# A change to a kernel

A Trainium2 kernel in Tile. Each change is traced through the code before it is run; then its result is given, and at the end why.

## The kernel

This version passes the check below. Parts that the changes do not touch are left out, as marked.

~~~python
from contextlib import ExitStack
import numpy as np
import concourse.bacc as bacc
import concourse.bass as bass
import concourse.tile as tile
from concourse import mybir
from concourse._compat import with_exitstack
from concourse.bass_utils import run_bass_kernel_spmd
from concourse.masks import make_identity
F32 = mybir.dt.float32
I32 = mybir.dt.int32
AF = mybir.ActivationFunctionType
ALU = mybir.AluOpType
AX = mybir.AxisListType
PSUM = bass.MemoryType.PSUM
P = 128
S = 1024
F = 512
FC = F // P
NT = S // P
GH, GD, NG, NL = 16, 32, 20, 11
GHC = P // GD
GCH = GH // GHC
NEG = 9000000000000000.0
H, D = 16, 64
INNER = H * D
MLP = 2048
MC = MLP // P
NGRP = 4
EPS = 1e-05
# ... lines 31 to 57 left out
):
    nc = tc.nc
    B = cond.shape[0]
    NTA = B * NT
    KV = B * NG
    def row(ap):
        return ap.unsqueeze(0)
    def evac(k, o, i):
        if k % 2 == 0:
            nc.scalar.copy(o, i)
        else:
            nc.vector.tensor_copy(o, i)
    cst = ctx.enter_context(tc.tile_pool(name="cst", bufs=1))
    ident = cst.tile([P, P], F32, name="ident")
    make_identity(nc, ident)
    eps = cst.tile([P, 1], F32, name="eps")
    nc.vector.memset(eps, EPS)
    def one_hot(k, b):
        return ident[32 * k : 32 * k + B, 32 * k + b : 32 * k + b + 1].to_broadcast([B, P])
    N_VEC = FC + 2 * FC + 2 * FC + MC + 6 * FC
    V_SELF, V_K, V_Q, V_1, V_MOD = 0, FC, 3 * FC, 5 * FC, 5 * FC + MC
    vecs = cst.tile([P, N_VEC], F32, name="vecs")
    modT = cst.tile([P, 4 * FC, B], F32, name="modT")
    SH_A, SC_A, SH_M, SC_M = 0, FC, 2 * FC, 3 * FC
    gates = cst.tile([P, F], F32, name="gates")
    mv1 = cst.tile([P, NTA, 2], F32, name="mv1")
    mv2 = cst.tile([P, NTA, 2], F32, name="mv2")
    rs1 = cst.tile([P, NTA], F32, name="rs1")
    rs2 = cst.tile([P, NTA], F32, name="rs2")
    def statistics(xt, mv, pool):
        st = pool.tile([P, 6], F32, name="st", tag="st", bufs=2)
        nc.vector.bn_stats(st, xt)
        nc.vector.bn_aggr(mv, st)
    def rstd(rs, mv, a, b):
        nc.scalar.activation(rs[:, a:b], mv[:, a:b, 1], AF.Sqrt, bias=eps)
        nc.vector.reciprocal(rs[:, a:b], rs[:, a:b])
    def spread(k, b, pg):
        nc.tensor.matmul(pg, lhsT=one_hot(k, b), rhs=gates[32 * k : 32 * k + B, :], start=True, stop=True)
        return pg
    x1d = [tc.dram_tile([P, F], F32, name=f"x1d{i}") for i in range(NTA)]
    x2d = [tc.dram_tile([P, F], F32, name=f"x2d{i}") for i in range(NTA)]
    with ExitStack() as gctx:
        KC0 = GH * 2 * NG // P
        HF = GH * NG
        gp = gctx.enter_context(tc.tile_pool(name="gp", bufs=1))
        kp = gp.tile([P, B, FC, 2 * HF], F32, name="kp")
        qbB = gp.tile([P, B, 2 * HF], F32, name="qbB")
        vb = gp.tile([P, B, KC0, P], F32, name="vb")
        qrB = gp.tile([P, B, F], F32, name="qrB")
        bsB = gp.tile([P, F], F32, name="bsB")
        wx = gp.tile([P, FC, F], F32, name="wx")
        scT = gp.tile([P, FC, 32], F32, name="scT")
        wb = gp.tile([P, NL], F32, name="wb")
        bb = gp.tile([P, 1], F32, name="bb")
        bmB = gp.tile([P, F], F32, name="bmB")
        boB = gp.tile([P, F], F32, name="boB")
        with ExitStack() as sctx:
            sp = sctx.enter_context(tc.tile_pool(name="sp", bufs=1))
            sps = sctx.enter_context(tc.tile_pool(name="sps", bufs=4, space=PSUM))
            mps = sctx.enter_context(tc.tile_pool(name="mps", bufs=2, space=PSUM))
            vcq = sp.tile([KV, 2 * F], F32, name="vcq")
            cnd = sp.tile([B, F], F32, name="cnd")
# ... lines 120 to 124 left out
            wq_in = sp.tile([P, FC, F], F32, name="wq_in")
            for t, src in ((wx, w_selfT[:F]), (wq_in, w_selfT[F:])):
                nc.sync.dma_start(t, src.rearrange("(c p) f -> p c f", p=P))
            rows = sp.tile([N_VEC, P], F32, name="rows")
# ... lines 129 to 137 left out
            for d in range(2):
                for src in (gwkT, gwq, gwoT):
                    t = sp.tile([P, FC, F], F32, name=f"w{d}", tag=f"w{len(ws)}")
                    nc.sync.dma_start(t, src[d].rearrange("(c p) f -> p c f", p=P))
                    ws.append(t)
            gboB = sp.tile([KV, 2, F], F32, name="gboB")
# ... lines 144 to 148 left out
            pv = sps.tile([P, F], F32, name="pv", tag="s")
            nc.tensor.transpose(pv[:, :N_VEC], rows, ident[:N_VEC, :N_VEC])
            nc.vector.tensor_copy(vecs, pv[:, :N_VEC])
            silu = sp.tile([B, F], F32, name="silu")
            nc.scalar.activation(silu, cnd, AF.Silu)
            condT = sp.tile([P, FC, B], F32, name="condT")
            nc.vector.memset(scT, 0.0)
            for t, src in ((condT, cnd), (scT[:, :, :B], silu)):
                pc = sps.tile([P, FC, B], F32, name="pc", tag="s")
# ... lines 158 to 160 left out
            pq = sps.tile([P, F], F32, name="pq", tag="s")
# ... lines 162 to 165 left out
            qrows = sp.tile([B, F], F32, name="qrows")
            nc.vector.tensor_copy(qrows, pq[:B])
            for b in range(B):
                pr = sps.tile([P, F], F32, name="pr", tag="s")
                nc.tensor.matmul(pr, lhsT=one_hot(0, b), rhs=qrows, start=True, stop=True)
                evac(b, qrB[:, b, :], pr)
            nz = sp.tile([KV, 1], F32, name="nz")
# ... lines 173 to 175 left out
            vcqT = sp.tile([P, 2 * FC, KV], F32, name="vcqT")
            for h in range(2):
                pt = sps.tile([P, FC, P], F32, name="pt", tag="s")
# ... lines 179 to 182 left out
            sfT = sp.tile([P, FC, KV], F32, name="sfT")
            for c in range(FC):
                pf = sps.tile([P, F], F32, name="pf", tag="s")
# ... lines 186 to 197 left out
            spr = sp.tile([KV, B, 2, GH, 2, NG], F32, name="spr")
# ... lines 199 to 205 left out
            own = sp.tile([P, KC0, GHC, GD], F32, name="own")
# ... lines 207 to 220 left out
            for d in range(2):
                wk, wq, wo = ws[3 * d : 3 * d + 3]
                pk = sps.tile([P, GCH, KV], F32, name="pk", tag="s")
# ... lines 224 to 232 left out
                po = sps.tile([P, F], F32, name="pvr", tag="s")
# ... lines 234 to 237 left out
                v = sp.tile([KV, F], F32, name="vrow", tag="vrow", bufs=2)
                nc.vector.tensor_tensor(v, po[:KV], gboB[:, d, :], ALU.add)
                vrow.append(v)
                kh = sp.tile([P, GCH, KV], F32, name="kh", tag="kh", bufs=2)
# ... lines 242 to 247 left out
                kbd = sp.tile([P, GCH, B, GHC, NG], F32, name="kbd", tag="kbd", bufs=2)
# ... lines 249 to 254 left out
                def placed(t, c):
                    return t.rearrange("p b (h d m) -> p b h d m", d=2, m=NG)[:, :, c * GHC : (c + 1) * GHC, d, :]
                for c in range(GCH):
                    flat = kbd[:, c].rearrange("p b h m -> p (b h m)")
                    for f in range(FC):
                        pw = sps.tile([P, B, GHC, NG], F32, name="pw", tag="s")
# ... lines 261 to 268 left out
                    pb = sps.tile([P, B, GHC, NG], F32, name="pb", tag="s")
# ... lines 270 to 277 left out
            for b in range(B):
                pv2 = mps.tile([P, KC0, P], F32, name="pv2", tag="m")
# ... lines 280 to 289 left out
        rp = ctx.enter_context(tc.tile_pool(name="rp", bufs=1, side="right", reuse_waits="tile"))
        qp = ctx.enter_context(tc.tile_pool(name="qp", bufs=1, side="right", reuse_waits="tile"))
        VB = 4
        xl, hT, wqk, wv, qT, kT, w1g, part = {}, {}, {}, {}, {}, {}, {}, {}
        NORM = ((x1d, mv1, rs1, SH_A, SC_A), (x2d, mv2, rs2, SH_M, SC_M))
        def norm_load(st, k):
            for i in range(k * VB, (k + 1) * VB):
                t = rp.tile([P, F], F32, name="xl", tag="xl", bufs=VB)
                nc.sync.dma_start(t, NORM[st][0][i])
                xl[st, i] = t
        def norm_row(st, i):
            _, mv, rs, _, _ = NORM[st]
            nc.vector.tensor_scalar(
                xl[st, i], xl[st, i], mv[:, i, 0:1], rs[:, i : i + 1], ALU.subtract, ALU.mult
            )
        def norm_rows(st, k):
            for i in range(k * VB, (k + 1) * VB):
                norm_row(st, i)
        def norm_T(st, k, c, bank, on_act=True):
# ... lines 309 to 312 left out
            elif c == 0:
                hT[st, k] = rp.tile([P, FC, VB * P], F32, name="hT", tag="hT", bufs=2)
# ... lines 315 to 324 left out
        def load_w(held, key, tag, src, cols):
            t = rp.tile([P, FC, 2, P], F32, name=tag, tag=tag, bufs=1 if tag == "wv" else 2)
            for k, col in enumerate(cols):
                nc.sync.dma_start(t[:, :, k, :], src[:, col : col + P].rearrange("(c p) f -> p c f", p=P))
            held[key] = t
        def load_qk(b, gp):
            load_w(wqk, (b, gp), "wqk", w_qkv, (gp * P, INNER + gp * P))
        def load_v(b, g):
            col = 2 * INNER + g * 2 * P
            load_w(wv, (b, g), "wv", w_qkv, (col, col + P))
        def load_w1(i, tag):
            load_w(w1g, i, tag, w1, (i * P, MLP // 2 + i * P))
        def mm_qk(b, gp, k, n, half, bank):
            held = (qT, kT)[k]
            if (b, gp) not in held:
                held[b, gp] = qp.tile([P, S], F32, name="qk"[k] + "T", tag="qk"[k] + "T", bufs=2)
# ... lines 341 to 357 left out
        HB = F // 2
        def sums_a(e, o, a11, a12, a21, a22):
            e.tensor_tensor(o[0], a21, a22, ALU.add)
            e.tensor_tensor(o[1], o[0], a11, ALU.subtract)
            e.tensor_tensor(a21, a11, a21, ALU.subtract)
            e.tensor_tensor(o[2], a12, o[1], ALU.subtract)
        def sums_b(e, o, b11, b12, b21, b22):
            e.tensor_tensor(o[0], b12, b11, ALU.subtract)
            e.tensor_tensor(o[1], b22, o[0], ALU.subtract)
            e.tensor_tensor(b12, b22, b12, ALU.subtract)
            e.tensor_tensor(o[2], b21, o[1], ALU.subtract)
        def seven(get, short, lhs, rhs, nk, room, done, nq=2, view=lambda t: t):
# ... lines 370 to 372 left out
            def product(t, which, fresh=False):
                for q in range(nq):
                    for k in range(nk):
                        nc.tensor.matmul(
                            t[:, q * width : (q + 1) * width],
                            lhsT=lhs(which, q, k),
                            rhs=rhs(which, q, k),
                            start=(fresh and q == 0 and k == 0),
                            stop=(k == nk - 1),
                            skip_group_check=True,
                        )
            def keep_c():
                s5.append(short())
                nc.scalar.copy(s5[0], c)
            def start_d():
                nc.vector.tensor_tensor(d, b, s5[0], ALU.add)
            def last():
                s6 = room()
                nc.vector.tensor_tensor(s6, view(b), view(s5[0]), ALU.add)
                done(1, 1, s6)
            return {
                "a": (lambda: product(a, 0, True), lambda: nc.scalar.copy(b, a)),
                "c": (lambda: product(c, 4, True), keep_c),
                "b": (lambda: product(b, 5), start_d),
                "a2": (lambda: product(a, 1), lambda: done(0, 0, a)),
                "b2": (lambda: product(b, 6), last),
                "d": (lambda: product(d, 2), lambda: done(0, 1, d)),
                "b3": (lambda: product(b, 3), lambda: done(1, 0, b)),
            }
        def with_four(**kw):
            parts = seven(**kw)
            def step(n):
                for f in parts[n]:
                    f()
            return [lambda n=n: step(n) for n in ("a", "c", "b", "a2", "b2", "d", "b3")]
        later = []
        def with_two(**kw):
            parts = seven(**kw)
            def step(names, order):
                for n in names:
                    parts[n][0]()
                later.extend(parts[n][1] for n in order)
            return [
                lambda names=names, order=order: step(names, order)
                for names, order in (("ca", "ca"), (("b", "a2"), ("a2", "b")), (("b2", "d"), ("b2", "d")), (("b3",), ("b3",)))
            ]
        ex, tx = {}, {}
        PIECE = {0: (0, 0), 1: (0, 1), 3: (1, 1), 6: (1, 0)}
        SUM_A, SUM_B = {4: 0, 5: 1, 2: 2}, {4: 0, 5: 1, 3: 2}
        def weight_sums(e, key, w, home):
            ex[key] = home()
            o = [ex[key][:, k * HB : (k + 1) * HB].rearrange("p (c f) -> p c f", c=2) for k in range(3)]
            sums_a(e, o, w[:, :2, 0, :], w[:, 2:, 0, :], w[:, :2, 1, :], w[:, 2:, 1, :])
        def of_weights(key, w, which, c):
            if which in SUM_A:
                at = SUM_A[which] * HB + c * P
                return ex[key][:, at : at + P]
            h, f = PIECE[which]
            return w[:, 2 * f + c, h, :]
        def row_sums(b):
            tx[b] = xp.tile([P, 6, F], F32, name="tx", tag="tx")
# ... lines 434 to 436 left out
            def one():
                nc.vector.tensor_tensor(o[0], b12, b11, ALU.subtract)
                nc.vector.tensor_tensor(o[1], b22, o[0], ALU.subtract)
            def two(k, e=nc.gpsimd):
                if k == 0:
                    e.tensor_tensor(b12, b22, b12, ALU.subtract)
                else:
                    e.tensor_tensor(o[2], b21, o[1], ALU.subtract)
            return one, two
        def of_rows(b, which, c):
            if which in SUM_B:
                return tx[b][:, 2 * SUM_B[which] + c, :]
            f, r = {0: (0, 0), 1: (1, 0), 2: (1, 1), 6: (0, 1)}[which]
            return hT[0, 2 * b + r][:, 2 * f + c, :]
        hs, hx = {}, {}
        def mlp_rows():
            h = hT[1, 0]
            if "mlp" not in tx:
                tx["mlp"] = xp.tile([P, 6, F], F32, name="tx", tag="tx")
            o = [tx["mlp"][:, k, :].rearrange("p (c r) -> p c r", c=2) for k in range(3)]
            sums_b(nc.gpsimd, o, h[:, :2, :HB], h[:, :2, HB:], h[:, 2:, :HB], h[:, 2:, HB:])
        def mlp_weights(e, i, home):
            weight_sums(e, i, w1g[i], home)
        def up_lhs(p):
            return lambda which, q, c: of_weights(2 * p + q, w1g[2 * p + q], which, c)
        def up_rhs(which, q, c):
            if which in SUM_B:
                return tx["mlp"][:, SUM_B[which], c * HB : (c + 1) * HB]
            f, r = {0: (0, 0), 1: (1, 0), 2: (1, 1), 6: (0, 1)}[which]
            return hT[1, 0][:, 2 * f + c, r * HB : (r + 1) * HB]
        def hidden(p, i, j):
            k = 2 * (2 * j + i)
            return hs[p][:, k : k + 2, :].rearrange("p q r -> p (q r)")
        def gelu(p, i, j, t):
            o = hidden(p, i, j)
            for q in (1, 0):
                m = i * MC // 2 + 2 * p + q
                cols = slice(q * HB, (q + 1) * HB)
                nc.scalar.activation(o[:, cols], t[:, cols], AF.Gelu, bias=vecs[:, V_1 + m : V_1 + m + 1])
        def up_sums(p):
            h = [hs[p][:, 2 * k : 2 * k + 2, :] for k in range(4)]
            sums_a(nc.vector, [hx[p][:, k] for k in range(3)], *h)
        ctx.enter_context(tc.manual_schedule())
        wp = gctx.enter_context(tc.tile_pool(name="wp", bufs=2, reuse_waits="tile"))
        ps = gctx.enter_context(tc.tile_pool(name="ps", bufs=1, space=PSUM))
        xs, adjs, xT, nzs, pfs, pas, sf, sfT2, msk, wts, att_t, softs = ({} for _ in range(12))
        def g_load(i):
            xs[i] = wp.tile([P, F], F32, name="xs", tag="xs", bufs=7)
            nc.sync.dma_start(xs[i], x[i * P : (i + 1) * P, :])
            adjs[i] = wp.tile([P, 2, NG * NL], I32, name="a", tag="a", bufs=2)
            for d in range(2):
                nc.sync.dma_start(adjs[i][:, d, :], adj[d, i * P : (i + 1) * P, :])
        def g_sum(i):
            nzs[i] = wp.tile([P, 1], F32, name="nz", tag="nz", bufs=4)
            junk = wp.tile([P, F], F32, name="junk", tag="junk", bufs=1)
            nc.scalar.activation(junk, xs[i], AF.Copy, accum_out=nzs[i])
        def opened(t):
            nc.tensor.matmul(t, lhsT=ident, rhs=wx[:, 0, : t.shape[-1]], start=True, stop=True)
        def g_start(i):
            pfs[i] = ps.tile([P, F], F32, name="pf", tag="pf", bufs=2)
            if i < 2:
                opened(pfs[i])
            nz = nzs.pop(i)
            nc.vector.tensor_scalar(nz, nz, 0.0, None, ALU.not_equal)
            nc.vector.scalar_tensor_tensor(pfs[i], qrB[:, i // NT, :], nz, bsB, ALU.mult, ALU.add)
        def g_startscores(i):
            pas[i] = ps.tile([P, 2, F], F32, name="pa", tag="pa")
            if i == 0:
                for n in range(2):
                    opened(pas[i][:, n, :])
            nc.scalar.copy(pas[i][:, :, :HF], qbB[:, i // NT, :].rearrange("p (n k) -> p n k", n=2))
        def g_xT(i):
            pt = ps.tile([P, FC, P], F32, name="pt", tag="tr")
            for c in range(FC):
                nc.tensor.transpose(pt[:, c, :], xs[i][:, c * P : (c + 1) * P], ident)
            xT[i] = wp.tile([P, FC, P], F32, name="xT", tag="xT")
            nc.scalar.copy(xT[i], pt)
        def g_self(i):
            for c in range(FC):
                nc.tensor.matmul(
                    pfs[i], lhsT=xT[i][:, c, :], rhs=wx[:, c, :], start=False, stop=(c == FC - 1),
                    skip_group_check=True,
                )
            del xT[i]
        def g_selfout(i):
            sf[i] = wp.tile([P, F], F32, name="sf", tag="sf", bufs=4)
            nc.scalar.copy(sf[i], pfs.pop(i))
        def g_selfT(i):
            pt = ps.tile([P, FC, P], F32, name="pt2", tag="tr")
            for c in range(FC):
                nc.tensor.transpose(pt[:, c, :], sf[i][:, c * P : (c + 1) * P], ident)
            sfT2[i] = wp.tile([P, FC, P], F32, name="sfT2", tag="sfT2", bufs=1)
            nc.scalar.copy(sfT2[i], pt)
        def g_mask1(i):
            af = wp.tile([P, 2 * NG, NL], F32, name="af", tag="af", bufs=1)
            nc.gpsimd.tensor_copy(af.rearrange("p m l -> p (m l)"), adjs.pop(i).rearrange("p d k -> p (d k)"))
            ab = wp.tile([P, 2 * NG, NL], F32, name="ab", tag="ab", bufs=1)
            nc.gpsimd.tensor_tensor(ab, af, wb.unsqueeze(1).to_broadcast([P, 2 * NG, NL]), ALU.mult)
            msk[i] = af, ab
        def g_mask2(i):
            af, ab = msk[i]
            on, add, mul = (wp.tile([P, 2 * NG], F32, name=n, tag=n) for n in ("on", "add", "mul"))
            nc.vector.tensor_reduce(on, af, axis=AX.X, op=ALU.add)
            nc.vector.tensor_reduce(add, ab, axis=AX.X, op=ALU.add)
            nc.vector.tensor_scalar(mul, on, 0.0, float(1.0 / np.sqrt(GD)), ALU.is_gt, ALU.mult)
            nc.vector.tensor_scalar(on, on, 0.0, -NEG, ALU.is_le, ALU.mult)
            nc.vector.scalar_tensor_tensor(add, add, bb, on, ALU.add, ALU.add)
            msk[i] = mul, add
# ... lines 545 to 557 left out
        def g_soft1(i):
            t = wp.tile([P, GH, 2 * NG], F32, name="t", tag="t", bufs=1)
            half = [P, 2, GH // 2, 2 * NG]
            nc.vector.tensor_tensor(
                t.rearrange("p (n h) k -> p n h k", n=2),
                pas.pop(i)[:, :, :HF].rearrange("p n (h k) -> p n h k", k=2 * NG),
                msk[i][0].unsqueeze(1).unsqueeze(1).to_broadcast(half),
                ALU.mult,
            )
            softs[i] = t
        def g_soft2(i):
            t = softs[i]
            nc.gpsimd.tensor_tensor(t, t, msk.pop(i)[1].unsqueeze(1).to_broadcast([P, GH, 2 * NG]), ALU.add)
        flat = [P, 2 * GH, NG]
        def g_soft3(i):
            mx = wp.tile([P, 2 * GH], F32, name="mx", tag="mx")
            tm = softs[i].rearrange("p h (d m) -> p (h d) m", d=2)
            nc.vector.tensor_reduce(mx, tm, axis=AX.X, op=ALU.max)
            nc.vector.tensor_tensor(tm, tm, mx.unsqueeze(2).to_broadcast(flat), ALU.subtract)
        def g_soft4(i):
            nc.scalar.activation(softs[i], softs[i], AF.Exp)
        def g_soft5(i):
            sm = wp.tile([P, 2 * GH], F32, name="sm2", tag="sm2")
            tm = softs.pop(i).rearrange("p h (d m) -> p (h d) m", d=2)
            nc.vector.tensor_reduce(sm, tm, axis=AX.X, op=ALU.add)
            nc.vector.reciprocal(sm, sm)
            wts[i] = wp.tile([P, 2 * GH, NG], F32, name="wts", tag="wts", bufs=1)
            nc.gpsimd.tensor_tensor(wts[i], tm, sm.unsqueeze(2).to_broadcast(flat), ALU.mult)
        def g_weightsT(i):
            att_t[i] = wp.tile([P, KC0, P], F32, name="wT", tag="wT", bufs=1)
            w = wts.pop(i).rearrange("p h m -> p (h m)")
            pt = ps.tile([P, KC0, P], F32, name="pt3", tag="wt")
            for k in range(KC0):
                nc.tensor.transpose(pt[:, k, :], w[:, k * P : (k + 1) * P], ident)
            nc.scalar.copy(att_t[i], pt)
        pos = {}
        def g_startattend(i):
            pos[i] = ps.tile([P, F], F32, name="po", tag="po")
            if i == 0:
                opened(pos[i])
            nc.scalar.copy(pos[i], sf.pop(i))
        def g_attend(i):
            for k in range(KC0):
                at = k * 3 * GD
                nc.tensor.matmul(
                    pos[i][:, at : at + P],
                    lhsT=att_t[i][:, k, :],
                    rhs=vb[:, i // NT, k, :],
                    start=False,
                    stop=(k == KC0 - 1),
                    skip_group_check=True,
                )
            del att_t[i]
        def g_rows(i):
            nc.vector.scalar_tensor_tensor(xs[i], pos.pop(i), 0.0, xs[i], ALU.max, ALU.add)
            nc.sync.dma_start(x1d[i], xs[i])
        mods = {}
        CW = F // 2
        def g_modload(r):
            kind, half = divmod(r, 2)
            if r == 2:
                for k, (at, bias) in enumerate(((2 * F, b_out), (5 * F, b2))):
                    nc.sync.dma_start(bmB[64 * k : 64 * (k + 1)], row(b_mod[at : at + F]).broadcast_to([64, F]))
                    nc.sync.dma_start(boB[64 * k + 32 : 64 * k + 64], row(bias).broadcast_to([32, F]))
            mods[r] = wp.tile([P, FC, 4, CW], F32, name="wm", tag="wm", bufs=1)
            for k, blk in enumerate(((0, 1, 3, 4), (2, 5))[kind]):
                at = blk * F + half * CW
                nc.sync.dma_start(mods[r][:, :, k, :], w_mod[:, at : at + CW].rearrange("(c p) f -> p c f", p=P))
        def g_mod(r):
            kind, half = divmod(r, 2)
            pm = ps.tile([P, F], F32, name="pm", tag="tr")
# ... lines 629 to 644 left out
            mrow = wp.tile([P, F], F32, name="mrow", tag="junk", bufs=1)
            nc.scalar.copy(mrow[:, :CW], pm[:, :CW])
            pt = ps.tile([P, 2, 4, 32], F32, name="ptm", tag="tr")
# ... lines 648 to 657 left out
        def do(f, i):
            if 0 <= i < NTA:
                f(i)
        def bank_l0(name):
            return ps.tile([P, F], F32, name=name, tag="tr")
        def bank_pf(name):
            return ps.tile([P, F], F32, name=name, tag="pf", bufs=2)
        todo = [(0, 0, k, n, half, bank_pf) for k in range(2) for n in range(2) for half in range(2)]
        def ahead(n):
            for _ in range(n):
                mm_qk(*todo.pop(0))
# ... lines 669 to 716 left out
    xp = ctx.enter_context(tc.tile_pool(name="xp", bufs=1, side="right", reuse_waits="tile"))
    vp = ctx.enter_context(tc.tile_pool(name="vp", bufs=1, side="right", reuse_waits="tile"))
    octx = ctx.enter_context(ExitStack())
    op_ = octx.enter_context(tc.tile_pool(name="op", bufs=1, side="right", reuse_waits="tile"))
    pctx = ctx.enter_context(ExitStack())
    ps = pctx.enter_context(tc.tile_pool(name="ps2", bufs=1, space=PSUM))
    with ExitStack() as actx:
        ap_ = actx.enter_context(tc.tile_pool(name="ap", bufs=1, reuse_waits="tile"))
        MM = dict(tag="mm", bufs=2)
        q1, q2 = (ps.tile([P, F], F32, name=n, tag=n) for n in ("q1", "q2"))
        two_banks = {"ma": q2, "mb": q1, "mc": q1, "md": q2}
        NP = 2 * NGRP
        GW = 2 * P
        U = 32
        KC = S // P
        QB = 256
        QT = QB // P
        NB = S // QB
        wout, gate = {}, {}
        vt, oT, xr, wn, wd, wT = {}, {}, {}, {}, {}, {}
        def bank(name):
            return ps.tile([P, F], F32, name=name, **MM)
        def load_out(b, g):
            t = op_.tile([P, 2, F], F32, name="wout", tag="wout", bufs=2)
            nc.sync.dma_start(t, w_out[g * GW : (g + 1) * GW, :].rearrange("(c p) f -> p c f", p=P))
            wout[b, g] = t
        def gate_out(b, g):
            t = wout[b, g]
            for p in range(2):
                nc.gpsimd.tensor_tensor(t[:, p, :], t[:, p, :], gate[b][0], ALU.mult)
        def load_rows(b, n):
            t = op_.tile([P, F], F32, name="xr", tag="xr", bufs=NT)
            nc.sync.dma_start(t, x1d[b * NT + n])
            xr[b, n] = t
        def gate_rows(b, n):
            nc.gpsimd.tensor_tensor(xr[b, n], xr[b, n], gate[b][1], ALU.add)
        def gates_of(b):
            got = []
            for k in range(2):
                t = op_.tile([P, F], F32, name=f"gate{k}", tag=f"gate{k}")
                nc.scalar.copy(t, spread(k, b, bank("pg")))
                got.append(t)
            gate[b] = got
        def short():
            return op_.tile([P, F], F32, name="s", tag="s", bufs=2)
        def home_ex():
            return xp.tile([P, 3 * HB], F32, name="ex", tag="ex", bufs=2)
        def qk_sums(b, gp):
            weight_sums(nc.gpsimd, ("qk", b, gp), wqk[b, gp], home_ex)
        def v_sums(b, g):
            weight_sums(nc.gpsimd, ("v", b, g), wv[b, g], home_ex)
        def keys_of(t):
            return t.rearrange("p (m k c) -> p m k c", c=4, k=32)
        def keys_at(b, gp, j):
            return kT[b, gp].rearrange("p (c m k) -> p m k c", c=4, m=NT)[:, 4 * j : 4 * j + 4]
        def qk_steps(b, gp):
            def room():
                return keys_at(b, gp, 1)
            def done(i, j, t):
                for k, held in enumerate((qT, kT)):
                    if (b, gp) not in held:
                        held[b, gp] = qp.tile([P, S], F32, name="qk"[k] + "T", tag="qk"[k] + "T", bufs=2)
                if i == 0:
                    nc.scalar.mul(qT[b, gp][:, j * F : (j + 1) * F], t, float(D**-0.5))
                elif j == 0:
                    nc.scalar.copy(keys_at(b, gp, 0), keys_of(t))
# ... lines 783 to 787 left out
        def v_steps(b, g):
            def at(i, j):
                if (b, g) not in vt:
                    vt[b, g] = vp.tile([P, NT, GW], F32, name="v", tag="v", bufs=2)
                return vt[b, g][:, VB * j : VB * (j + 1), i * P : (i + 1) * P]
            def rows_of(t):
                return t.rearrange("p (n f) -> p n f", n=VB)
            def done(i, j, t):
                if (i, j) != (1, 1):
                    nc.scalar.copy(at(i, j), rows_of(t))
# ... lines 798 to 802 left out
        def attend(b, gp, k):
            po = ps.tile([P, QB], F32, name="pav", **MM)
# ... lines 805 to 815 left out
            if k == 0:
                oT[b, gp] = op_.tile([P, S], F32, name="oT", tag="oT", bufs=3)
# ... lines 818 to 821 left out
        def project(b, g, n):
            po = ps.tile([P, F], F32, name="pout", **MM)
# ... lines 824 to 837 left out
        def scores(b, gp, t):
            sc = [ps.tile([P, S], F32, name="psc", tag="sc", bufs=2) for _ in range(2)]
# ... lines 840 to 850 left out
        def largest(sc):
            mx = ap_.tile([P, 1], F32, name="mx", tag="mx", bufs=4)
            nc.vector.tensor_reduce(mx, sc, axis=AX.X, op=ALU.max, negate=True)
            return mx
        def weights(sc, mx):
            w = ap_.tile([P, S], F32, name="w", tag="w", bufs=4)
            sm = ap_.tile([P, 1], F32, name="sm", tag="sm", bufs=4)
            nc.scalar.activation(w, sc, AF.Exp, bias=mx, accum_out=sm)
            return w, sm
        def scaled(j, w, sm):
            nc.vector.reciprocal(sm, sm)
            if j == 0:
                nc.scalar.mul(w, w, sm)
            else:
                nc.gpsimd.tensor_scalar(w, w, sm, None, ALU.mult)
        def turn(b, gp, t, j):
            k, at = divmod(t, QT)
            if at == 0:
                wd[j] = ap_.tile([P, 4 * KC, QT, U], F32, name="wd", tag=f"wd{j}", bufs=1 + j)
                if j == 0:
                    wT[b, gp, k] = ap_.tile([P, 2, 4, KC, QT * U], F32, name="wT", tag="wT", bufs=2)
            nc.vector.transpose(wd[j][:, :, at, :], wn.pop((b, gp, t, j)).rearrange("p (m k) -> p m k", k=U))
            if at == QT - 1:
                flat = wd[j].rearrange("p m t q -> p (m t q)")
                for u in range(4):
                    nc.sync.dma_start(
                        wT[b, gp, k][:, j, u].rearrange("p m q -> p (m q)"), flat[U * u : U * (u + 1), :]
                    )
        def home_q(tag):
            return lambda: qp.tile([P, S], F32, name="ex", tag=tag, bufs=2)
        def home_v():
            return vp.tile([P, NT, GW], F32, name="hs", tag="v", bufs=2)
        def halves():
            two = [ps.tile([P, S], F32, name="up", tag="sc", bufs=2) for _ in range(2)]
            return {n: two[k // 2][:, k % 2 * F : (k % 2 + 1) * F] for k, n in enumerate(("ma", "mb", "mc", "md"))}
        fill = []
        NS = B * NP * NT
        LAG = 4
        chain = []
        def add(lo, hi, units, place, f, *args):
            fill.append((lo, hi, units, place, lambda: f(*args)))
        def add_steps(lo, hi, units, steps):
            for k, f in enumerate(steps):
                chain.append(len(fill))
                add(lo + k, hi + k, units * (1 if k == 3 else 2), 2, f)
        ORDER = (
            ("qk", 0, -5, -5, -11, -8), ("v", 0, -1, 0, -12, -6), ("qk", 1, 2, 3, -5, -2),
            ("qk", 2, 8, 11, 2, 5), ("v", 1, 9, 16, 4, 6), ("qk", 3, 16, 19, 10, 13),
            ("qk", 4, 24, 27, 18, 21), ("v", 2, 25, 31, 20, 22), ("qk", 5, 32, 35, 26, 29),
            ("qk", 6, 40, 43, 34, 37), ("v", 3, 40, 47, 35, 38), ("qk", 7, 48, 48, 42, 45),
        )
        for b in range(B):
            s0 = b * NP * NT
            for kind, n, lo, hi, ld, sm in ORDER:
                if b == 0 and lo < 8:
                    if (kind, n) == ("qk", 0):
                        continue
                    lo, hi, sm = (0, 0, -1) if kind == "v" else (4, 4, 1)
                units, load, sums, steps = (
                    (1, load_qk, qk_sums, qk_steps) if kind == "qk" else (1.05, load_v, v_sums, v_steps)
                )
                if b > 0 or lo >= 8:
                    add(s0 + ld, s0 + ld, 0, 0, load, b, n)
                add(s0 + sm, s0 + sm, 0, 4, sums, b, n)
                add_steps(s0 + lo, s0 + hi, units, steps(b, n))
            for gp in range(NP):
                g, p = divmod(gp, 2)
                at = s0 + gp * NT
                if gp == 0 and b > 0:
                    for h, (ld, rws, tr) in enumerate(
                        ((-16, (-15, -14, -14, -13), -12), (-10, (-9, -9, -8, -8), -7))
                    ):
                        add(at + ld, at + ld, 0, 0, norm_load, 0, 2 * b + h)
                        for n, rw in enumerate(rws):
                            add(at + rw, at + rw, 0, 4, norm_row, 0, (2 * b + h) * VB + n)
# ... lines 926 to 931 left out
                for k in range(NB):
                    lo = at + QT * k + LAG
                    add(lo, lo + (lo < NS - 8), 2, 1, attend, b, gp, k)
                if p == 1:
                    for n in range(NT):
                        lo = at + QT * (NB - 1) + LAG + (3 if g == 0 else 2)
                        add(lo, lo + 7, 1, 2, project, b, g, n)
                if gp == 0:
                    lo = max(at - 3, 0)
                    add(lo, lo, 0.5, 2, gates_of, b)
                    for n in range(NT):
                        lo = at + (1 + n if b == 0 else 13 + n // 2)
                        add(lo, lo, 0, 0, load_rows, b, n)
                        add(lo + 1, lo + 1, 0, 4, gate_rows, b, n)
                if p == 0:
                    add(at + 8, at + 8, 0, 0, load_out, b, g)
                    add(at + 9, at + 9, 0, 4, gate_out, b, g)
        add(3, 3, 0, 4, rstd, rs1, mv1, NT, NTA)
        add(NS - 20, NS - 20, 0, 4, rstd, rs2, mv2, 0, 3 * NT)
        add(NS - 16, NS - 16, 0, 0, norm_load, 1, 0)
        for n in range(VB):
            add(NS - 15 + n, NS - 15 + n, 0, 4, norm_row, 1, n)
        for c in range(FC):
            add(NS - 11 + c // 2, NS - 11 + c // 2, 0.4, 3, norm_T, 1, 0, c, bank)
        def put_w1(i, t):
            w1g[i] = t
            for k in range(2):
                col = k * MLP // 2 + i * P
                nc.sync.dma_start(t[:, :, k, :], w1[:, col : col + P].rearrange("(c p) f -> p c f", p=P))
        def put_w1_rows():
            t = rp.tile([P, FC, VB * P], F32, name="w1h", tag="hT", bufs=2)
            for k in range(2):
                put_w1(3 + k, t[:, :, k * HB : (k + 1) * HB].rearrange("p c (k f) -> p c k f", k=2))
        for i in range(3):
            add(NS - 12 + i, NS - 12 + i, 0, 0, load_w1, i, "wqk" if i < 2 else "wv")
        add(NS - 7, NS - 7, 0, 0, put_w1_rows)
        add(NS - 8, NS - 8, 0, 4, mlp_rows)
        for i in range(4):
            at = NS - (10, 9, 6, 5)[i]
            add(at, at, 0, 4, mlp_weights, nc.gpsimd, i, home_ex if i < 2 else home_q("qk"[i - 2] + "T"))
        def room0():
            hs[0] = hs.get(0) or home_v()
            return hidden(0, 1, 1)
        def done0(i, j, t):
            hs[0] = hs.get(0) or home_v()
            if (i, j) != (1, 1):
                nc.scalar.copy(hidden(0, i, j), t)
# ... lines 979 to 982 left out
        where = [f[0] for f in fill]
        inside = set(chain)
        def load_of(ks):
            used = {}
            for k in ks:
                used[where[k]] = used.get(where[k], 0) + fill[k][2]
            return used
        def order_chain():
            used = load_of(k for k in range(len(fill)) if k not in inside)
            best = {0: (0, ())}
            for s in range(-8, NS):
                new = {}
                for n, (cost, at) in best.items():
                    load = used.get(s, 0)
                    for m in range(2):
                        if m > 0:
                            if n + m > len(chain) or not fill[chain[n + m - 1]][0] <= s <= fill[chain[n + m - 1]][1]:
                                break
                            load += fill[chain[n + m - 1]][2]
                        if n + m < len(chain) and fill[chain[n + m]][1] <= s:
                            continue
                        c = cost + load * load
                        if n + m not in new or c < new[n + m][0]:
                            new[n + m] = c, (at, (s,) * m)
                best = new
            at = best[len(chain)][1]
            slots = []
            while at:
                at, part_ = at
                slots.append(part_)
            for k, s in zip(chain, [s for part_ in reversed(slots) for s in part_]):
                where[k] = s
        def order_others():
            used = load_of(range(len(fill)))
            moved = True
            while moved:
                moved = False
                for k, (lo, hi, units, _, _) in enumerate(fill):
                    if k in inside:
                        continue
                    to = min(range(lo, hi + 1), key=lambda s: used.get(s, 0) - (units if s == where[k] else 0))
                    if used.get(to, 0) + units < used[where[k]] - 1e-9:
                        used[where[k]] -= units
                        used[to] = used.get(to, 0) + units
                        where[k] = to
                        moved = True
        for _ in range(4):
            order_chain()
            order_others()
        kinds = {}
        for k, f in enumerate(fill):
            if k not in inside:
                kinds.setdefault((f[0], f[1], f[2], f[3]), []).append(k)
        for ks in kinds.values():
            for k, w in zip(ks, sorted(where[k] for k in ks)):
                where[k] = w
        def emit(a, b):
            for s in range(a, b):
                for _, k in sorted((f[3], k) for k, f in enumerate(fill) if where[k] == s):
                    fill[k][4]()
        first_sums, more_sums = row_sums(0)
        first_sums()
# ... lines 1045 to 1047 left out
        before = None
        for s in range(NS + 1):
# ... lines 1050 to 1064 left out
            if s < NS:
# ... lines 1066 to 1068 left out
                before = now
            if s < NS:
                emit(s, s + 1)
        sc_banks = halves()
        late = []
        second = with_four(
            get=sc_banks.get, short=short, lhs=up_lhs(1), rhs=up_rhs, nk=2, room=short,
            done=lambda i, j, t: late.append((i, j, t)),
        )
        for k in (0, 3):
            second[k]()
        for i in (5, 6):
            t = home_q("qk"[i - 5] + "T")()
            put_w1(i, t.rearrange("p (c k f) -> p c k f", c=FC, k=2))
        for i in range(2):
            for j in range(2):
                gelu(0, i, j, hidden(0, i, j))
        emit(NS, NS + 2)
        for k in (1, 2, 4, 5, 6):
            second[k]()
        emit(NS + 2, NS + 4)
        hs[1] = home_v()
        for i, j, t in late:
            gelu(1, i, j, t)
    with ExitStack() as mctx:
        mp = mctx.enter_context(tc.tile_pool(name="mp", bufs=1, reuse_waits="tile"))
        hs[2] = mp.tile([P, NT, HB], F32, name="hs2")
        hs[3] = mp.tile([P, NT, HB], F32, name="hs3")
        put_w1(7, mp.tile([P, FC, 2, P], F32, name="w1_7"))
        for i in range(4, MC // 2):
            mlp_weights(nc.vector, i, lambda: mp.tile([P, 3 * HB], F32, name="ex", tag="ex", bufs=4))
        emit(NS + 4, NS + 24)
        octx.close()
        pctx.close()
        mp2 = mctx.enter_context(tc.tile_pool(name="mp2", bufs=1, reuse_waits="tile"))
        ps = mctx.enter_context(tc.tile_pool(name="ps3", bufs=1, space=PSUM))
        w2s = [mp2.tile([P, 4, F], F32, name=f"w2_{k}") for k in range(4)]
        for k in (0, 2, 1, 3):
            nc.sync.dma_start(w2s[k], w2[k * F : (k + 1) * F, :].rearrange("(c p) f -> p c f", p=P))
        w2x = [mp2.tile([P, 3, 4, HB], F32, name=f"w2x{k}") for k in range(2)]
        for p in range(4):
            hx[p] = mp2.tile([P, 3, 2, HB], F32, name=f"hx{p}")
        up_banks, dn_banks = (
            {n: ps.tile([P, F], F32, name=n + x) for n in ("ma", "mb", "mc", "md")} for x in "ud"
# ... lines 1113 to 1116 left out
        gate2, bias2 = (tx["mlp"][:, k, :] for k in (3, 4))
        def dn_lhs(which, t, c):
            p, q = divmod(c, 2)
            rows = slice(t * P, (t + 1) * P)
            at = {4: 0, 5: 1, 2: 2}.get(which)
            if at is not None:
                return hx[p][:, at, q, rows]
            return hs[p][:, 2 * {0: 0, 1: 1, 6: 2, 3: 3}[which] + q, rows]
        def dn_rhs(which, t, c):
            k, r = divmod(c, 4)
            at = {4: 0, 5: 1, 3: 2}.get(which)
            if at is not None:
                return w2x[k][:, at, r, :]
            h, f = {0: (0, 0), 1: (1, 0), 2: (1, 1), 6: (0, 1)}[which]
            return w2s[2 * h + k][:, r, f * HB : (f + 1) * HB]
        def new_bank(name):
            flip.append(0)
            return up_banks[("ma", "mc")[len(flip) % 2]]
        def short():
            return mp2.tile([P, F], F32, name="s", tag="s", bufs=3)
# ... lines 1137 to 1139 left out
        for k in range(NB2):
# ... lines 1141 to 1161 left out
            def between():
# ... lines 1163 to 1170 left out
                for n in range(VB):
                    i = k * VB + n
                    rows2[n] = rp.tile([P, F], F32, name="x2", tag="xl", bufs=VB)
# ... lines 1174 to 1176 left out
                for n in range(VB):
                    nc.gpsimd.tensor_tensor(rows2[n], rows2[n], bias2, ALU.add)
            def dn_done(i, j, t):
                y = t if (i, j) == (1, 1) else short()
                g = gate2[:, j * HB : (j + 1) * HB].unsqueeze(1).to_broadcast([P, 2, HB])
                nc.vector.tensor_tensor(
                    y.rearrange("p (t f) -> p t f", t=2), t.rearrange("p (t f) -> p t f", t=2), g, ALU.mult
                )
                for n in range(2):
                    o = rows2[2 * i + n][:, j * HB : (j + 1) * HB]
                    nc.vector.tensor_tensor(o, o, y[:, n * HB : (n + 1) * HB], ALU.add)
                    if (i, j) in ((0, 1), (1, 0)):
                        at = k * VB + 2 * i + n
                        nc.sync.dma_start(out[at * P : (at + 1) * P, :], rows2[2 * i + n])
            steps = with_four(
                get=dn_banks.get, short=short, lhs=dn_lhs, rhs=dn_rhs, nk=MC // 2, room=short, done=dn_done
# ... lines 1193 to 1203 left out
):
# ... lines 1205 to 1234 left out
    for name, a in ins.items():
        a = np.ascontiguousarray(a)
        arrays[f"in_{name}"] = a
        args.append(nc.dram_tensor(f"in_{name}", a.shape, mybir.dt.from_np(a.dtype), kind="ExternalInput").ap())
    args.append(nc.dram_tensor("out_0", (nb * s, f), F32, kind="ExternalOutput").ap())
# ... lines 1240 to 1244 left out
~~~

## The check

Each version is built for the chip and then run in the instruction-level simulator with its race detector on. The run must end, and the outputs must be finite and agree with the reference within bounds. A version can fail by a data race, a semaphore race, a deadlock, NaN or inf, wrong values, a read of memory that it has not written, or a refusal by the build. The simulator fills memory that was never written with NaN and refuses most reads of bytes that still belong to an earlier tile. Tile gives a tile its slot at its first write; tiles of one tag take their slots in the order in which the code first writes them, while other ready work may be reordered; a deadlock over slots is found when the kernel is built. The race detector takes semaphore waits and drains, with what follows from them, as order. Queue order serves between TensorE's matmuls and transposes, except in the row-tile case below; on another engine it does not order a compute instruction's write after an earlier compute instruction's read, whatever the distance. It also counts as data races, when nothing orders them, two engines on one PSUM bank and 32-partition quadrant, reads included; two matmuls from different row tiles of one tiling mode into one bank and quadrant; and two Pool instructions in which different Q7 cores both read or both write the same 16 partitions, the cores being counted from each operand's start partition. A wait on an engine's compute instruction covers its earlier compute instructions. Most reads of SBUF or PSUM bytes last written under another tensor's name are refused, padding included.

## Change 1, to the kernel above

~~~diff
--- before.py
+++ after.py
@@ -387,7 +387,7 @@
             def start_d():
                 nc.vector.tensor_tensor(d, b, s5[0], ALU.add)
             def last():
-                s6 = room()
+                s6 = room() if room else s5[0]
                 nc.vector.tensor_tensor(s6, view(b), view(s5[0]), ALU.add)
                 done(1, 1, s6)
             return {
@@ -737,7 +737,7 @@
         def bank(name):
             return ps.tile([P, F], F32, name=name, **MM)
         def load_out(b, g):
-            t = op_.tile([P, 2, F], F32, name="wout", tag="wout", bufs=2)
+            t = op_.tile([P, 2, F], F32, name="wout", tag="wout", bufs=1)
             nc.sync.dma_start(t, w_out[g * GW : (g + 1) * GW, :].rearrange("(c p) f -> p c f", p=P))
             wout[b, g] = t
         def gate_out(b, g):
@@ -758,9 +758,9 @@
                 got.append(t)
             gate[b] = got
         def short():
-            return op_.tile([P, F], F32, name="s", tag="s", bufs=2)
+            return op_.tile([P, F], F32, name="s", tag="s", bufs=1)
         def home_ex():
-            return xp.tile([P, 3 * HB], F32, name="ex", tag="ex", bufs=2)
+            return xp.tile([P, 3 * HB], F32, name="ex", tag="ex", bufs=1)
         def qk_sums(b, gp):
             weight_sums(nc.gpsimd, ("qk", b, gp), wqk[b, gp], home_ex)
         def v_sums(b, g):
@@ -866,7 +866,7 @@
         def turn(b, gp, t, j):
             k, at = divmod(t, QT)
             if at == 0:
-                wd[j] = ap_.tile([P, 4 * KC, QT, U], F32, name="wd", tag=f"wd{j}", bufs=1 + j)
+                wd[j] = ap_.tile([P, 4 * KC, QT, U], F32, name="wd", tag=f"wd{j}", bufs=2)
                 if j == 0:
                     wT[b, gp, k] = ap_.tile([P, 2, 4, KC, QT * U], F32, name="wT", tag="wT", bufs=2)
             nc.vector.transpose(wd[j][:, :, at, :], wn.pop((b, gp, t, j)).rearrange("p (m k) -> p m k", k=U))
@@ -894,25 +894,32 @@
                 chain.append(len(fill))
                 add(lo + k, hi + k, units * (1 if k == 3 else 2), 2, f)
         ORDER = (
-            ("qk", 0, -5, -5, -11, -8), ("v", 0, -1, 0, -12, -6), ("qk", 1, 2, 3, -5, -2),
-            ("qk", 2, 8, 11, 2, 5), ("v", 1, 9, 16, 4, 6), ("qk", 3, 16, 19, 10, 13),
-            ("qk", 4, 24, 27, 18, 21), ("v", 2, 25, 31, 20, 22), ("qk", 5, 32, 35, 26, 29),
-            ("qk", 6, 40, 43, 34, 37), ("v", 3, 40, 47, 35, 38), ("qk", 7, 48, 48, 42, 45),
+            ("qk", 0, -5, -5), ("v", 0, -1, 0), ("qk", 1, 2, 3), ("qk", 2, 8, 11), ("v", 1, 9, 16), ("qk", 3, 16, 19),
+            ("qk", 4, 24, 27), ("v", 2, 25, 31), ("qk", 5, 32, 35), ("qk", 6, 40, 43), ("v", 3, 40, 47), ("qk", 7, 48, 48),
         )
+        ends = {"qk": [None, None], "v": []}
+        behind = []
         for b in range(B):
             s0 = b * NP * NT
-            for kind, n, lo, hi, ld, sm in ORDER:
+            for kind, n, lo, hi in ORDER:
                 if b == 0 and lo < 8:
                     if (kind, n) == ("qk", 0):
+                        ends[kind] = ends[kind][1:]
                         continue
-                    lo, hi, sm = (0, 0, -1) if kind == "v" else (4, 4, 1)
+                    lo, hi = (0, 0) if kind == "v" else (4, 4)
                 units, load, sums, steps = (
                     (1, load_qk, qk_sums, qk_steps) if kind == "qk" else (1.05, load_v, v_sums, v_steps)
                 )
                 if b > 0 or lo >= 8:
-                    add(s0 + ld, s0 + ld, 0, 0, load, b, n)
-                add(s0 + sm, s0 + sm, 0, 4, sums, b, n)
+                    old = ends[kind].pop(0)
+                    if old is not None:
+                        behind.append((len(fill), old, 1))
+                    add(-1, -1, 0, 0, load, b, n)
+                if chain:
+                    behind.append((len(fill), chain[-2], 0))
+                add(-1, -1, 0, 4, sums, b, n)
                 add_steps(s0 + lo, s0 + hi, units, steps(b, n))
+                ends[kind].append(chain[-1])
             for gp in range(NP):
                 g, p = divmod(gp, 2)
                 at = s0 + gp * NT
@@ -944,8 +951,8 @@
                         add(lo, lo, 0, 0, load_rows, b, n)
                         add(lo + 1, lo + 1, 0, 4, gate_rows, b, n)
                 if p == 0:
-                    add(at + 8, at + 8, 0, 0, load_out, b, g)
-                    add(at + 9, at + 9, 0, 4, gate_out, b, g)
+                    add(at + 16, at + 16, 0, 0, load_out, b, g)
+                    add(at + 17, at + 17, 0, 4, gate_out, b, g)
         add(3, 3, 0, 4, rstd, rs1, mv1, NT, NTA)
         add(NS - 20, NS - 20, 0, 4, rstd, rs2, mv2, 0, 3 * NT)
         add(NS - 16, NS - 16, 0, 0, norm_load, 1, 0)
@@ -966,9 +973,9 @@
             add(NS - 12 + i, NS - 12 + i, 0, 0, load_w1, i, "wqk" if i < 2 else "wv")
         add(NS - 7, NS - 7, 0, 0, put_w1_rows)
         add(NS - 8, NS - 8, 0, 4, mlp_rows)
-        for i in range(4):
-            at = NS - (10, 9, 6, 5)[i]
-            add(at, at, 0, 4, mlp_weights, nc.gpsimd, i, home_ex if i < 2 else home_q("qk"[i - 2] + "T"))
+        for i in range(3):
+            at = NS - (10, 9, 6)[i]
+            add(at, at, 0, 4, mlp_weights, nc.gpsimd, i, home_q("qk"[i - 1] + "T") if i > 0 else home_ex)
         def room0():
             hs[0] = hs.get(0) or home_v()
             return hidden(0, 1, 1)
@@ -1029,9 +1036,11 @@
         for _ in range(4):
             order_chain()
             order_others()
+        for k, n, late in behind:
+            where[k] = where[n] + late
         kinds = {}
         for k, f in enumerate(fill):
-            if k not in inside:
+            if k not in inside and k not in {k for k, _, _ in behind}:
                 kinds.setdefault((f[0], f[1], f[2], f[3]), []).append(k)
         for ks in kinds.values():
             for k, w in zip(ks, sorted(where[k] for k in ks)):
@@ -1072,14 +1081,14 @@
         sc_banks = halves()
         late = []
         second = with_four(
-            get=sc_banks.get, short=short, lhs=up_lhs(1), rhs=up_rhs, nk=2, room=short,
+            get=sc_banks.get, short=short, lhs=up_lhs(1), rhs=up_rhs, nk=2,
+            room=None,
             done=lambda i, j, t: late.append((i, j, t)),
         )
         for k in (0, 3):
             second[k]()
-        for i in (5, 6):
-            t = home_q("qk"[i - 5] + "T")()
-            put_w1(i, t.rearrange("p (c k f) -> p c k f", c=FC, k=2))
+        put_w1(5, home_q("qT")().rearrange("p (c k f) -> p c k f", c=FC, k=2))
+        mlp_weights(nc.vector, 3, home_q("kT"))
         for i in range(2):
             for j in range(2):
                 gelu(0, i, j, hidden(0, i, j))
@@ -1094,7 +1103,8 @@
         mp = mctx.enter_context(tc.tile_pool(name="mp", bufs=1, reuse_waits="tile"))
         hs[2] = mp.tile([P, NT, HB], F32, name="hs2")
         hs[3] = mp.tile([P, NT, HB], F32, name="hs3")
-        put_w1(7, mp.tile([P, FC, 2, P], F32, name="w1_7"))
+        for i in (6, 7):
+            put_w1(i, mp.tile([P, FC, 2, P], F32, name=f"w1_{i}"))
         for i in range(4, MC // 2):
             mlp_weights(nc.vector, i, lambda: mp.tile([P, 3 * HB], F32, name="ex", tag="ex", bufs=4))
         emit(NS + 4, NS + 24)
@@ -1133,7 +1143,7 @@
             flip.append(0)
             return up_banks[("ma", "mc")[len(flip) % 2]]
         def short():
-            return mp2.tile([P, F], F32, name="s", tag="s", bufs=3)
+            return mp2.tile([P, F], F32, name="s", tag="s", bufs=2)
         flip = []
         rows2 = {}
         NB2 = NTA // VB
@@ -1189,7 +1199,7 @@
                         at = k * VB + 2 * i + n
                         nc.sync.dma_start(out[at * P : (at + 1) * P, :], rows2[2 * i + n])
             steps = with_four(
-                get=dn_banks.get, short=short, lhs=dn_lhs, rhs=dn_rhs, nk=MC // 2, room=short, done=dn_done
+                get=dn_banks.get, short=short, lhs=dn_lhs, rhs=dn_rhs, nk=MC // 2, room=None, done=dn_done
             )
             for n, f in enumerate(steps):
                 f()
~~~

### Trace

1. Hunks in order.
- a. `last()`: `s6` falls back to `s5[0]` when `room` is None (in-place add).
- b. Tag `wout`, bufs 2 to 1.
- c. Attention tag `s`, 2 to 1; tag `ex` in `xp`, 2 to 1.
- d. Tag `wd0`, 1 to 2.
- e. `ORDER` loses `ld`, `sm`; loads and sums are placed through `behind`, relative to chain steps.
- f. `load_out`/`gate_out` move from `at+8/9` to `at+16/17`.
- g. `mlp_weights` for i=0..2 only; homes `ex`, `qT`, `kT`.
- h. `where[k] = where[n] + late`; `kinds` skips those entries.
- i. `second` gets `room=None`; w1 5 goes in `qT`, `ex[3]` in `kT` on VectorE.
- j. w1 6 and 7 go in `mp`.
- k. MLP tag `s`, 3 to 2; down steps get `room=None`.

2. Constants. `B` is not printed; `add(NS - 20, ..., rstd, rs2, mv2, 0, 3 * NT)` fits B=4, NS=256. The last batch starts at NS-64; its pair gp=7 starts at NS-8. `emit` sorts by place within a slot: loads 0, attend 1, chain steps 2, sums 4.

3. Hunk a. Is the in-place add sound? It writes `s5[0]`, whose earlier read is `start_d` in step "b", before "b2". Steps "d" and "b3" do not read `s5`. Output and second input cover the same elements, one PSUM input only. Tile tracks the write after read, so this closes.

4. Tag `ex` with one slot. Which products read `ex`? `SUM_A` holds 4, 5, 2. In `with_two` the steps are (c,a), (b,a2), (b2,d), (b3): product 2 is step 2, which is `chain[-2]` for four steps. The next sums get `where[chain[-2]] + 0`, place 4, after the place 2 step. Lines 783 to 787 and 798 to 802, which choose the helper, are left out; `k == 3` weighting and `two_banks` fit four steps. `order_chain` puts at most one step per slot (`m in range(2)`), so the new group's step 0 is at least two slots later. The first sums (v 0, chain empty) stay at -1, the slot they had before. The slot is free each time it is asked for.

5. Loads against sums. b=0: skipping qk 0 leaves `ends["qk"]=[None]`. v 0 and qk 1 add no load. qk 2 pops None: its load sits at slot -1, wanting the slot of `wqk` 0; when qk 0's products are emitted is left out (step 11). qk 3 pops qk 1's end. v n pops v n-1's end, plus 1; product 3 in "b3" reads `PIECE[3]`, so the end is the right release. Is a load always before its sums? v 1: load after v 0's end (slot 3, so 4); sums at qk 2's step 2, at least 10. qk 3: load after qk 1's end (8); sums at v 1's step 2. Next batch v 0: load after v 3's end; sums at next qk 0's step 2, with qk 7 in between. qk 0 of b+1: load after qk 6's end; sums at qk 7's step 2. One full group always lies between, so the dictionary entries exist.

6. Tag `wout` with one slot. `project(b, g, n)` has `lo = at_odd + 6 + 4 + 2` (+3 for g=0), `hi = lo + 7`; with `at_odd = at + 8` this is at+20..at+27 (at+21..at+28). The load at at+16 and gate at at+17 come before. The next group's load is at at+32, after at+28. For g=3 of the last batch, at=NS-16: load NS, gate NS+1, projects NS+4..NS+11. `emit(NS, NS+2)` and `emit(NS+4, NS+24)` cover them. Group 2's projects end at NS-5, so the slot is free at NS.

7. Tag `s` in the attention phase. In `with_two`, `keep_c` takes the tile and `last` releases it after step 2, both through `later`; the next group's `keep_c` is two steps on. At the tail, the printed `room0` shows group 0 of the up projection still in `fill` (lines 979 to 982 left out). `second[0]` and `second[3]` are "a" and "a2": no `short()`. `second[1]` ("c") runs after `emit(NS, NS+2)`. The tile is held in `late` until `gelu(1, ...)`, and nothing printed asks for `s` before then. Before the change `second` held two tiles; it holds one now, matching the pool.

8. `ex[0]` at NS-10 with one slot: the last user is qk 7, fixed at 48..51, i.e. NS-16..NS-13. No sums follow it. Closed. v 3 precedes qk 7 in the chain.

9. Tag `qT`, two slots. Write order: qT6, qT7, `ex[1]` at NS-9, w1 5 after the loop. Does `ex[1]` find qT6's slot free? Pair 6 scores run s=NS-16..NS-9. In the loop `emit(s, s + 1)` is the last statement, after the score lines of trip s, so qT6's readers are already emitted if `scores` for trip s runs in trip s or earlier (lines 1050 to 1068 left out). The old code used NS-6. Even if GpSimd waits, the readers are TensorE matmuls that do not need `ex[1]`. w1 5 takes qT7's slot, free after the loop; earlier code made it take the same position in the sequence. Shape: `3 * HB` = 768 columns inside [P, 1024].

10. Tag `kT`. Order: kT6, kT7, `ex[2]` at NS-6 (kT6's slot), `ex[3]` after the loop (kT7's slot). w1g[2] loads at NS-10, before NS-6. Is `ex[3]` ready for its readers? `second[0]` uses product 0, `second[3]` product 1, both from `PIECE`, not `ex`. But `sums_a` rewrites `a21` = `w[:, :2, 1, :]` in place; product 0 reads h=0,f=0 and product 1 h=0,f=1, so both are untouched by it. Product 6 (h=1,f=0) needs the rewritten value and runs in `second[4]`, after `mlp_weights(nc.vector, 3, ...)`. Products 4, 5, 2 also come after. Operands are all SBUF starting at partition 0, legal for VectorE. w1g[3] was loaded at NS-7.

11. The load of qk 2 at -1. In the old code `qk_sums` for v 0 ran at -1 and this load at 2. Who reads `wqk[0,0]`? `todo` holds `mm_qk(0, 0, ...)` run by `ahead` in the graph phase, before the attention block. So its readers precede slot -1, and the slot is free; `wqk[0,1]` holds the other slot. Slot -1 is emitted, since v 0's sums lived there.

12. Hunks j, k. w1 4 comes from `put_w1_rows`, 5 from step 9, 6 and 7 from `mp`, all before `mlp_weights` for 4..7. Space: `mp` grows 4 KiB per partition; `wout` -4, `s` -2, `ex` -3 KiB; `wd0` +8 KiB (32·2·32·4 bytes) in `ap`, net -1 KiB in the attention phase. In the final phase `ex` -3, `s` -2, w1 6 +4, net -1 KiB. Tag `s` in `mp2`: one down group holds `s5` from "c" to "b2", plus `y` at "a2", two tiles; `y` is released inside `dn_done`. Interleaved up groups (lines 1141 to 1170, 1193 to 1203 left out) could hold a third; the printed lines do not show it. `dn_done(1,1)` scales `s5[0]` in place, after its last other read.

13. Weighing. No printed line gives a race, an unwritten read or a certain slot cycle. The riskiest accesses are the single `ex` slot, closed by `behind.append((len(fill), chain[-2], 0))`, and `s` with two slots in `mp2`, where a deadlock is possible only through unseen interleaving. The forecast is a pass.

Verdict before the run: it passes the check (chance of passing: 66 in 100).

### Result

The version deadlocked.

~~~text
DeadlockException: Deadlock detected!
Tile gate0_6544 (needed by I-6547, InstTensorCopy from kernel.py::757) is waiting for a slot of tag 'gate0' (without tag= or offset=, a tile's tag is its name) of pool 'op' (bufs=1); all of that tag's slots are held by gate0_3599.
Tile pav_6589 (needed by I-6590, InstMatmult from kernel.py::809) is waiting for a slot of tag 'mm' of pool 'ps2' (bufs=2); all of that tag's slots are held by pg_6545, pg_6549.
If the tiles on a line above must be live at the same time, raise bufs= for their tag or give some of them another tag.
  line 1250, in kernel: with tile.TileContext(nc) as tc:
~~~

## Trying a fix

The message says that I-6547, the copy in `gates_of`, needs a new `gate0`, while `gate0_3599` holds the tag's only slot. The fault is an ordering fault that step 6 missed, because it followed `wout` alone. For g=3, `at` is the batch's start + 48. The change moved `gate_out` from `at + 9` to `at + 17`, so its read of `gate[b][0]` moved from slot 57 to slot 65 of the batch, which is slot 1 of the next. The next `gates_of` still runs at slot -3 of that batch, so the slot's release lies behind its own request. The two spreads, `pg_6545` and `pg_6549`, then hold both `mm` banks against `pav_6589`. A repair must put the later `gates_of` behind slot 1 but ahead of its first reader, `gate_rows` at slot 14. Slot 2 does so and keeps `wout` and `gate0` single. The `gate1` readers end at slot 17 of their own batch, so that tag has no such overlap.

~~~diff
--- before.py
+++ after.py
@@ -945,5 +945,5 @@
                         add(lo, lo + 7, 1, 2, project, b, g, n)
                 if gp == 0:
-                    lo = max(at - 3, 0)
+                    lo = at + 2 if b > 0 else 0
                     add(lo, lo, 0.5, 2, gates_of, b)
                     for n in range(NT):
~~~

The last `gate_out` of the old batch is now emitted at slot 1 and the new `gates_of` at slot 2, so `gate0` is released first; batch 0 keeps slot 0. No tile or space is added. The two spreads now compete for `mm` banks in another slot, among the same kinds of users. The remaining risk is a fault hidden behind this one, most likely at the tail or in `s` of `mp2`, where lines are left out. Chance of passing: 80 in 100.

The patched version passed the check.

The run confirms that the build completes and the check passes with `gates_of` at slot 2 for later batches. It was not run on a chip. The patch cures the fault for the check and keeps the later `gate_out` and every single-slot tag; it gives up five slots of lead for `gates_of`. "A repair must put the later `gates_of` behind slot 1" is too strict: a second `gate0` slot would remove that need, though whether it fits is unproven.

## Why change 1 failed

The rule comes from the code and the message, for this hand-placed schedule under `tc.manual_schedule()`: the safe order for a one-slot tag is to emit its last read before the next tile's first write. A read emitted later can be reached only if neither its engine's queue nor its inputs wait for that write. Here, by inference from the printed lines, they do: the copy waits on ScalarE with the later `Exp` activations behind it, and GpSimd's `scaled`, which needs their results, comes before `gate_out`. The original `at + 9` gave slot 57 of the batch, before the next `gates_of` at slot 61, and that protected these lines.

On a chip. The build stops while the instructions are being ordered, so no program exists and nothing reaches a chip.

The trace in hindsight. Step 6 went wrong by omission. It said "The load at at+16 and gate at at+17 come before" and followed only the tag `wout`. Its numbers recount correctly. It assumed that a later `gate_out` matters only to `project`, and did not list the other operand, `gate[b][0]`.

Three printed lines would have shown the fault: `tag=f"gate{k}"` with no `bufs`, `op_` with `bufs=1`, and `lo = max(at - 3, 0)` for `gates_of`. Step 6 took absolute slots for group 3 only in the last batch, where no `gates_of` follows.

Step 13's "No printed line gives a race, an unwritten read or a certain slot cycle" is therefore false. Step 11 also misnames v 0's sums as `qk_sums`; they are `v_sums`.

The accesses that step 13 ranked as the riskiest, the single `ex` slot and `s` with two slots in `mp2`, are unchanged in the patched version. It passed, so the check finds no fault in either.

To carry over. When a change moves an instruction later in a hand-placed schedule, list every tile it reads or writes, including those whose pools the diff leaves alone. For a tag of n slots, compare the new position with the first write of the nth tile after it, at a batch boundary in the middle too, not only at the last batch.
